# A change to a kernel

A Trainium2 kernel in Tile for eight cores. Each change is traced through the code before it is run; then its result is given, and at the end why.

## The inputs

From the reference program:

~~~python
kernel_name = 'mk_adaln_ffn_d2_seqx_r4_6e4a70'
~~~

The reference program's inputs, by name, type and shape, before any split over the cores:

~~~text
x: bfloat16 [64, 64, 256]
cond_512: bfloat16 [64, 128]
L0_cond_weight: bfloat16 [256, 256]
L0_cond_bias: bfloat16 [256]
L0_cond_affine_w: bfloat16 [256, 128]
L0_cond_affine_b: bfloat16 [256]
L0_ffn_w1: bfloat16 [1024, 256]
L0_ffn_conv_w: bfloat16 [1024, 1, 3]
L0_ffn_conv_b: bfloat16 [1024]
L0_ffn_w2: bfloat16 [256, 1024]
L1_cond_W_dec: bfloat16 [128, 7710]
L1_cond_b_dec: bfloat16 [7710]
L1_cond_V: bfloat16 [30, 256]
L1_ffn_W_fc: bfloat16 [1024, 256]
L1_ffn_ln_w: bfloat16 [1024]
L1_ffn_ln_b: bfloat16 [1024]
L1_ffn_W_proj: bfloat16 [256, 1024]
~~~

## The kernel

This version passes the check below.

~~~python
import contextlib
import numpy as np
import concourse.bass as bass
import concourse.tile as tile
from concourse import mybir
from concourse.kernels.custom_comms.operand import get_peer_info
from concourse.libnrt import ArmIdentity, PhysicalAddress
A = mybir.AluOpType
AF = mybir.ActivationFunctionType
DT = mybir.dt
BF, F32, F16, I16 = DT.bfloat16, DT.float32, DT.float16, DT.int16
PSUM = bass.MemoryType.PSUM
POOL, SP = mybir.EngineType.Pool, mybir.EngineType.SP
NARMS = 256
SCHEDULE = [
    (21, "ACT", -1, 0), (25, "PE", 0, 0), (2, "PE", 1, 0), (26, "ACT", -1, 0), (0, "PE", 2, 0), (4, "DVE", -1, 0),
    (11, "PE", 3, 0), (27, "POOL", -1, 0), (3, "ACT", -1, 0), (1, "DVE", -1, 0), (8, "PE", 4, 0), (12, "DVE", -1, 0),
    (40, "POOL", -1, 0), (111, "PE", 5, 0), (5, "PE", 6, 0), (78, "PE", 0, 0), (9, "ACT", -1, 0), (6, "DVE", -1, 0),
    (103, "PE", 2, 0), (13, "ACT", -1, 0), (86, "PE", 1, 0), (10, "DVE", -1, 0), (104, "ACT", -1, 0), (7, "DVE", -1, 0),
    (87, "DVE", -1, 0), (14, "PE", 6, 1), (79, "DVE", -1, 0), (88, "PE", 3, 0), (131, "POOL", -1, 0), (15, "ACT", -1, 0),
    (28, "PE", 4, 0), (22, "ACT", -1, 0), (80, "PE", 1, 0), (16, "DVE", -1, 0), (29, "DVE", -1, 0), (58, "PE", 2, 0),
    (24, "ACT", -1, 0), (105, "PE", 0, 0), (30, "DVE", -1, 0), (17, "POOL", -1, 0), (82, "PE", 6, 0), (31, "DVE", -1, 0),
    (90, "PE", 4, 0), (130, "POOL", -1, 0), (59, "ACT", -1, 0), (19, "ACT", -1, 0), (41, "DVE", -1, 0), (81, "PE", -1, 0),
    (83, "ACT", -1, 0), (89, "PE", -1, 0), (107, "PE", 2, 0), (91, "ACT", -1, 0), (42, "DVE", -1, 0), (106, "PE", -1, 0),
    (23, "ACT", -1, 0), (84, "DVE", -1, 0), (143, "PE", 6, 0), (129, "POOL", -1, 0), (43, "PE", 4, 0), (92, "DVE", -1, 0),
    (144, "ACT", -1, 0), (76, "PE", -1, 0), (85, "DVE", -1, 0), (53, "ACT", -1, 0), (32, "PE", 1, 0), (93, "DVE", -1, 0),
    (77, "PE", -1, 0), (54, "POOL", -1, 0), (33, "ACT", -1, 0), (94, "DVE", -1, 0), (34, "POOL", -1, 0), (75, "PE", -1, 0),
    (95, "DVE", -1, 0), (96, "DVE", -1, 0), (97, "DVE", -1, 0), (134, "PE", 3, 0), (112, "ACT", -1, 0), (99, "DVE", -1, 0),
    (137, "PE", 6, 0), (98, "DVE", -1, 0), (132, "POOL", -1, 0), (100, "DVE", -1, 0), (115, "PE", 4, 0), (135, "ACT", -1, 0),
    (101, "PE", 1, 0), (116, "DVE", -1, 0), (113, "PE", 5, 0), (138, "ACT", -1, 0), (102, "DVE", -1, 0), (114, "PE", -1, 0),
    (35, "PE", 3, 0), (133, "ACT", -1, 0), (108, "DVE", -1, 0), (136, "POOL", -1, 0), (150, "PE", 4, 0), (36, "DVE", -1, 0),
    (117, "DVE", -1, 0), (145, "PE", 1, 0), (37, "DVE", -1, 0), (109, "DVE", -1, 0), (128, "POOL", -1, 0), (156, "PE", 6, 0),
    (38, "DVE", -1, 0), (118, "DVE", -1, 0), (146, "ACT", -1, 0), (110, "DVE", -1, 0), (162, "PE", 2, 0), (151, "ACT", -1, 0),
    (39, "DVE", -1, 0), (139, "POOL", -1, 0), (119, "DVE", -1, 0), (44, "DVE", -1, 0), (147, "PE", 3, 0), (47, "ACT", -1, 0),
    (121, "DVE", -1, 0), (163, "DVE", -1, 0), (157, "ACT", -1, 0), (152, "PE", 5, 0), (140, "POOL", -1, 0), (120, "DVE", -1, 0),
    (45, "DVE", -1, 0), (148, "ACT", -1, 0), (122, "DVE", -1, 0), (124, "DVE", -1, 0), (46, "PE", 0, 0), (123, "DVE", -1, 0),
    (158, "PE", 1, 0), (153, "ACT", -1, 0), (125, "DVE", -1, 0), (149, "DVE", -1, 0), (20, "DVE", -1, 0), (55, "DVE", -1, 0),
    (126, "PE", 4, 0), (48, "DVE", -1, 0), (159, "ACT", -1, 0), (56, "POOL", -1, 0), (164, "PE", 2, 0), (154, "DVE", -1, 0),
    (127, "DVE", -1, 0), (155, "DVE", -1, 0), (168, "PE", 6, 0), (160, "DVE", -1, 0), (165, "ACT", -1, 0), (50, "DVE", -1, 0),
    (142, "SP", -1, 0), (185, "PE", 3, 0), (161, "DVE", -1, 0), (141, "SP", -1, 0), (51, "DVE", -1, 0), (169, "ACT", -1, 0),
    (173, "PE", 5, 0), (166, "DVE", -1, 0), (186, "ACT", -1, 0), (167, "DVE", -1, 0), (52, "PE", 0, 0), (170, "PE", 4, 0),
    (174, "ACT", -1, 0), (191, "DVE", -1, 0), (63, "DVE", -1, 0), (62, "DVE", -1, 0), (192, "PE", 1, 0), (187, "PE", 2, 0),
    (171, "ACT", -1, 0), (193, "DVE", -1, 0), (194, "DVE", -1, 0), (179, "PE", 6, 0), (196, "DVE", -1, 0), (195, "DVE", -1, 0),
    (198, "ACT", -1, 0), (172, "DVE", -1, 0), (188, "ACT", -1, 0), (197, "DVE", -1, 0), (64, "PE", 3, 0), (199, "PE", 5, 0),
    (180, "DVE", -1, 0), (175, "PE", 0, 0), (65, "ACT", -1, 0), (200, "ACT", -1, 0), (66, "POOL", -1, 0), (189, "DVE", -1, 0),
    (201, "POOL", -1, 0), (202, "DVE", -1, 0), (49, "PE", 1, 0), (181, "PE", 4, 0), (176, "ACT", -1, 0), (203, "DVE", -1, 0),
    (212, "DVE", -1, 0), (213, "POOL", -1, 0), (57, "ACT", -1, 0), (204, "DVE", -1, 0), (182, "ACT", -1, 0), (205, "DVE", -1, 0),
    (60, "PE", 2, 1), (177, "DVE", -1, 0), (214, "POOL", -1, 0), (206, "PE", 3, 0), (215, "DVE", -1, 0), (178, "DVE", -1, 0),
    (61, "ACT", -1, 0), (255, "ACT", -1, 0), (74, "POOL", -1, 0), (183, "DVE", -1, 0), (216, "DVE", -1, 0), (184, "DVE", -1, 0),
    (217, "PE", 6, 0), (207, "DVE", -1, 0), (190, "DVE", -1, 0), (67, "DVE", -1, 0), (223, "DVE", -1, 0), (208, "PE", 5, 0),
    (68, "DVE", -1, 0), (218, "DVE", -1, 0), (224, "PE", 0, 0), (209, "ACT", -1, 0), (69, "DVE", -1, 0), (225, "DVE", -1, 0),
    (219, "PE", 1, 0), (210, "PE", 4, 0), (71, "PE", 2, 0), (220, "ACT", -1, 0), (226, "DVE", -1, 0), (70, "PE", 3, 0),
    (227, "DVE", -1, 0), (211, "ACT", -1, 0), (228, "DVE", -1, 0), (230, "DVE", -1, 0), (221, "PE", 6, 0), (229, "DVE", -1, 0),
    (72, "DVE", -1, 0), (73, "ACT", -1, 0), (231, "PE", 5, 0), (257, "PE", 0, 0), (222, "DVE", -1, 0), (256, "POOL", -1, 0),
    (232, "ACT", -1, 0), (262, "PE", 1, 0), (258, "ACT", -1, 0), (281, "PE", 4, 0), (233, "DVE", -1, 0), (235, "POOL", -1, 0),
    (276, "PE", 2, 0), (263, "ACT", -1, 0), (234, "DVE", -1, 0), (261, "PE", 3, 0), (246, "POOL", -1, 0), (264, "ACT", -1, 0),
    (236, "DVE", -1, 0), (266, "PE", -1, 0), (237, "DVE", -1, 0), (244, "POOL", -1, 0), (277, "ACT", -1, 0), (245, "DVE", -1, 0),
    (238, "PE", 6, 0), (282, "ACT", -1, 0), (259, "DVE", -1, 0), (248, "DVE", -1, 0), (275, "POOL", -1, 0), (283, "ACT", -1, 0),
    (247, "DVE", -1, 0), (267, "DVE", -1, 0), (260, "PE", 5, 0), (265, "PE", -1, 0), (268, "DVE", -1, 0), (249, "PE", 0, 0),
    (278, "ACT", -1, 0), (271, "DVE", -1, 0), (269, "DVE", -1, 0), (239, "DVE", -1, 0), (270, "POOL", -1, 0), (279, "PE", 1, 0),
    (284, "PE", -1, 0), (240, "PE", 2, 0), (250, "DVE", -1, 0), (294, "POOL", -1, 0), (280, "PE", 4, 0), (241, "ACT", -1, 0),
    (272, "DVE", -1, 0), (251, "PE", 3, 0), (242, "PE", 5, 0), (285, "PE", -1, 0), (273, "POOL", -1, 0), (252, "DVE", -1, 0),
    (243, "DVE", -1, 0), (253, "PE", 6, 0), (295, "PE", 0, 0), (286, "ACT", -1, 0), (254, "DVE", -1, 0), (300, "PE", 2, 0),
    (287, "DVE", -1, 0), (296, "ACT", -1, 0), (18, "DVE", -1, 0), (314, "PE", 3, 0), (288, "DVE", -1, 0), (290, "DVE", -1, 0),
    (318, "PE", 5, 0), (289, "POOL", -1, 0), (301, "ACT", -1, 0), (299, "PE", 6, 0), (297, "DVE", -1, 0), (319, "ACT", -1, 0),
    (313, "POOL", -1, 0), (291, "DVE", -1, 0), (274, "SP", -1, 0), (304, "PE", -1, 0), (315, "ACT", -1, 0), (302, "DVE", -1, 0),
    (298, "PE", 1, 0), (292, "POOL", -1, 0), (305, "DVE", -1, 0), (303, "PE", -1, 0), (306, "DVE", -1, 0), (316, "PE", 0, 0),
    (309, "DVE", -1, 0), (320, "PE", -1, 0), (307, "DVE", -1, 0), (317, "PE", 4, 0), (322, "ACT", -1, 0), (323, "DVE", -1, 0),
    (308, "POOL", -1, 0), (321, "PE", -1, 0), (324, "DVE", -1, 0), (310, "DVE", -1, 0), (325, "POOL", -1, 0), (293, "SP", -1, 0),
    (326, "DVE", -1, 0), (311, "POOL", -1, 0), (327, "DVE", -1, 0), (328, "POOL", -1, 0), (312, "SP", -1, 0), (329, "SP", -1, 0),
]
class Plan:
    def __init__(self, start, known):
        self.ops, self.start, self.known = [], start, known
    def op(self, engs, r=(), w=(), ps=None, lat=None, bias=0):
        self.ops.append(dict(engs=engs, r=tuple(r), w=tuple(w), ps=ps, lat=lat))
    def order(self):
        return SCHEDULE
def input_shard_spec():
    b = ("core_a", "core_b", "hbm")
    return {
        "x": (b, None, None),
        "cond_512": (b, None),
        "L0_ffn_w1": (b, None),
        "L0_ffn_w2": (None, b),
        "L1_ffn_W_fc": (b, None),
        "L1_ffn_W_proj": (None, b),
        "L1_ffn_ln_w": (b,),
        "L1_ffn_ln_b": (b,),
    }
def _ranks():
    table = {}
    for k in range(NARMS):
        arm = ArmIdentity(k, n=NARMS)
        table[(arm.node_id_4, arm.logical)] = arm.pa
    return table
def kernel(tc: tile.TileContext, ins: dict, outs: list) -> None:
    nc = tc.nc
    out = outs[0]
    v, s, g, pe = nc.vector, nc.scalar, nc.gpsimd, nc.tensor
    ranks = _ranks()
    PE_, ACT, DVE = mybir.EngineType.PE, mybir.EngineType.Activation, mybir.EngineType.DVE
    with (
        tc.tile_pool(name="const", bufs=1) as cp,
        tc.tile_pool(name="spare", bufs=1, space=PSUM) as sp_,
        tc.manual_schedule(engines={PE_, ACT, DVE, POOL, SP}),
        contextlib.ExitStack() as es,
    ):
        pools = [es.enter_context(tc.tile_pool(name=f"ps{b}", bufs=1, space=PSUM)) for b in range(7)]
        def T(shape, dt, name):
            return cp.tile(shape, dt, name=name)
        def bank(b, shape, dt=F32):
            per = 512 if dt == F32 else 1024
            n = int(np.prod(shape[1:]))
            assert n <= per
            t = pools[b].tile([128, per], dt, name="ps")[0:shape[0], 0:n]
            if len(shape) == 3:
                t = t.rearrange("p (a b) -> p a b", b=shape[2])
            elif len(shape) == 4:
                t = t.rearrange("p (a b c) -> p a b c", b=shape[2], c=shape[3])
            return t
        aff = T([128, 2, 128], BF, "aff")
        cond = T([8, 128], BF, "cond")
        wt = T([128, 2, 256], BF, "wt")
        x = T([128, 4, 256], BF, "x")
        wsh = [T([128, 256], BF, f"wsh{i}") for i in range(4)]
        wds = T([128, 960], BF, "wds")
        wtail = T([128, 30], BF, "wtail")
        bds = T([64, 960], BF, "bds")
        Us = T([64, 960], BF, "Us")
        Uf = T([64, 960], F32, "Uf")
        landc = T([128, 8, 8], BF, "landc")
        udram = nc.dram_tensor("u_rows", [8, 8, 960], BF)
        V = T([30, 256], BF, "V")
        cw = T([128, 8, 3], BF, "cw")
        cb = T([128, 8], BF, "cb")
        lnw = T([128, 1], BF, "lnw")
        lnb = T([128, 1], BF, "lnb")
        affb = T([128, 2], BF, "affb")
        biasT = T([128, 2], BF, "biasT")
        bdec2 = T([30, 1], BF, "bdec2")
        landm = [T([1, 8, n], F32, f"landm{n}") for n in (1, 3)]
        land1 = T([128, 8, 256], BF, "land1")
        land2 = T([128, 8, 256], BF, "land2")
        land3 = T([128, 8, 386], BF, "land3")
        lands = T([128, 8, 4], F32, "lands")
        land = [T([128, 8, 256], BF, f"dst{t}") for t in range(4)]
        junk = T([128, 512], BF, "junk")
        epsd = T([128, 1], F32, "epsd")
        ident = T([128, 128], BF, "ident")
        identf = T([128, 128], F32, "identf")
        onesf = T([128, 128], F32, "onesf")
        onesb = T([128, 128], BF, "onesb")
        mhalf = T([128, 1], F32, "mhalf")
        lneps = T([128, 1], F32, "lneps")
        g2 = T([128, 3, 8, 128], BF, "g2")
        msq = T([128, 4], F32, "msq")
        Vp = T([128, 2, 128], BF, "Vp")
        U = T([128, 2, 8, 128], BF, "U")
        u256 = T([128, 8], F32, "u256")
        hpad = T([128, 8, 8, 66], BF, "hpad")
        diag = T([128, 8, 3, 128], BF, "diag")
        y = T([128, 4, 257], F32, "y")
        gt = T([128, 4, 8, 129], BF, "gt")
        pay = T([128, 386], BF, "pay")
        pw = T([128, 256], BF, "pw")
        csum = T([128, 4], F32, "csum")
        wide = T([128, 512], BF, "wide")
        nsync, nact, npool = nc.sync.dma_start, s.dma_start, g.dma_start
        nsync(wsh[0][:], ins["L0_ffn_w1"][:, :])
        nact(aff[:], ins["L0_cond_affine_w"][:, :].rearrange("(j p) w -> p j w", p=128))
        nsync(cond[:], ins["cond_512"][:, :])
        nact(wt[:], ins["L0_cond_weight"][:, :].rearrange("(j p) c -> p j c", p=128))
        nsync(affb[:], ins["L0_cond_affine_b"][:].rearrange("(j p) -> p j", p=128))
        nsync(x[:], ins["x"][:, :, :].rearrange("b s c -> (b s) c").rearrange("(t p) c -> p t c", p=128))
        nsync(wsh[1][:].rearrange("p (d h) -> p d h", d=2), ins["L0_ffn_w2"][:, :].rearrange("(d p) h -> p d h", p=128))
        nsync(wsh[2][:], ins["L1_ffn_W_fc"][:, :])
        nsync(wsh[3][:].rearrange("p (d h) -> p d h", d=2), ins["L1_ffn_W_proj"][:, :].rearrange("(d p) h -> p d h", p=128))
        nsync(V[:], ins["L1_cond_V"][:, :])
        nsync(lnw[:], ins["L1_ffn_ln_w"][:].rearrange("(p o) -> p o", o=1))
        nsync(lnb[:], ins["L1_ffn_ln_b"][:].rearrange("(p o) -> p o", o=1))
        nsync(cb[:], ins["L0_ffn_conv_b"][:].rearrange("(j p) -> p j", p=128))
        nsync(bdec2[:], ins["L1_cond_b_dec"][7680:7710].rearrange("(p o) -> p o", o=1))
        nsync(wtail[:], ins["L1_cond_W_dec"][:, 7680:7710])
        rank = nc.sync.partition_id()
        nsync(wds[:], ins["L1_cond_W_dec"][:, bass.ds(rank * 960, 960)])
        nsync(bds[:], ins["L1_cond_b_dec"][bass.ds(rank * 960, 960)].rearrange("(o c) -> o c", o=1).to_broadcast([64, 960]))
        v.memset(epsd[:], 1e-8)
        v.memset(wide[:], 0.0)
        s.activation(junk[0:1, 0:1], epsd[0:1, :], AF.Sqrt)
        g.memset(ident[:], 0.0)
        g.affine_select(out=ident[:], in_=ident[:], compare_op=A.not_equal, fill=1.0, base=0, pattern=[[-1, 128]], channel_multiplier=1)
        cc_ = es.enter_context(tc.collective(
            replica_groups=[list(range(8))],
            shared_outs=[l[:] for l in [*landm, landc, land1, land2, land3, lands, *land]] + [udram[:, :, :]], sems=13))
        npool(biasT[:], ins["L0_cond_bias"][:].rearrange("(j p) -> p j", p=128))
        npool(cw[:], ins["L0_ffn_conv_w"][:, :, :].rearrange("(j p) o k -> p j (o k)", p=128))
        v.memset(onesf[:], 1.0)
        v.memset(onesb[:], 1.0)
        v.memset(mhalf[:], -0.5)
        v.memset(hpad[:].rearrange("p j b s -> p (j b) s")[:, :, 0:66:65], 0.0)
        v.memset(Vp[:], 0.0)
        v.memset(u256[:], 0.0)
        v.memset(gt[:, :, :, 128:129], 1.0)
        v.memset(y[:, :, 256:257], 1e-5)
        v.memset(pay[:, 384:386], 1.0)
        v.memset(lneps[:], 1e-5)
        spare = sp_.tile([128, 512], F32, name="spare")
        def filler():
            pe.matmul(spare[:], lhsT=wide[:, 0:128], rhs=wide[:], start=True, stop=True)
        PS = {}
        plan = Plan(
            {"PE": 12320, "ACT": 11660, "DVE": 9800, "POOL": 12000, "SP": 16500},
            dict(w0=11550, cond=11850, aff=11950, wt=12850, affb=13000, x=13300, biasT=14100, w1=14400, w2=14600, w3=15400, cw=15100, V=15500,
                 lnw=15600, lnb=15700, cb=16200, bd2=16400, wtail=16600, wds=18600, bds=19000, idle0=17100, idle1=17100, idle2=17100, ident=9350))
        op = plan.op
        gain = float(1.0 / np.sqrt(128).astype(np.float32))
        def one(eng, dur, fn, **kw):
            op({eng: (dur, fn)}, **kw)
        affT = T([128, 2, 128], BF, "affT")
        condT = T([128, 8], BF, "condT")
        wT = T([128, 2, 256], BF, "wT")
        wsq = T([128, 2, 256], BF, "wsq")
        st = T([128, 2, 8], F32, "st")
        st2 = T([128, 2, 8], BF, "st2")
        affbf = T([128, 2], F32, "affbf")
        cbf = T([128, 8], F32, "cbf")
        absacc = T([128, 4], F32, "absacc")
        msend = T([128, 4], F32, "msend")
        ms = T([128, 4], F32, "ms")
        mr = T([128, 4], F32, "mr")
        junk2 = T([128, 256], BF, "junk2")
        lnf = T([128, 2], F32, "lnf")
        qi4 = T([128, 4, 256], I16, "qi4")
        q4 = T([128, 4, 256], BF, "q4")
        w1s = T([128, 256], BF, "w1s")
        w2s = T([128, 256], BF, "w2s")
        fs = T([128, 2, 128], BF, "fs")
        xmT = T([128, 2, 8, 64], BF, "xmT")
        dsq = T([128, 2, 8], F32, "dsq")
        dcoT = T([128, 4, 8], BF, "dcoT")
        Ds = T([128, 4, 256], F32, "Ds")
        xq = T([128, 4, 256], BF, "xq")
        xqT = T([128, 2, 4, 128], BF, "xqT")
        am = T([128, 4], F32, "am")
        sc = T([128, 4], F32, "sc")
        sd = T([128, 4], F32, "sd")
        qi = T([128, 4, 256], I16, "qi")
        def tr_many(dst, srcs, idn=None):
            for d, a in zip(dst, srcs):
                pe.transpose(d, a, ident[:] if idn is None else idn)
        one("PE", 116, lambda: pe.transpose(PS["pcond"], cond[:], ident[0:8, 0:8]), r=["cond", "ident"], ps=("pcond", [128, 8], BF))
        op({"DVE": (69, lambda: v.tensor_copy(condT[:], PS["pcond"])), "ACT": (60, lambda: s.copy(condT[:], PS["pcond"]))}, r=["pcond"], w=["condT"])
        def share(k, dst, src, n=16):
            cc_.remote_dma_broadcast_einops(dst[:], src, remote_sem=cc_.sems[k], repeat="R p f -> S p R f")
            cc_.wait_inc(cc_.sems[k], n, acquire=[dst[:]])
        one("PE", 220, lambda: [pe.transpose(PS["paff"][:, j, :], aff[:, j, :], ident[:]) for j in range(2)], r=["aff", "ident"], ps=("paff", [128, 2, 128], BF))
        op({"DVE": (198, lambda: v.tensor_copy(affT[:], PS["paff"])), "ACT": (264, lambda: s.copy(affT[:], PS["paff"]))}, r=["paff"], w=["affT"])
        op({"DVE": (70, lambda: v.tensor_copy(affbf[:], affb[:])), "ACT": (60, lambda: s.copy(affbf[:], affb[:]))}, r=["affb"], w=["affbf"])
        one("PE", 50, lambda: [pe.matmul(PS["pst"][:, j, :], lhsT=affT[:, j, :], rhs=condT[:], start=True, stop=True) for j in range(2)], r=["affT", "condT"], ps=("pst", [128, 2, 8], F32))
        def f_st():
            for j in range(2):
                v.tensor_scalar(st[:, j, :], PS["pst"][:, j, :], gain, affbf[:, j:j + 1], A.mult, A.add)
        one("DVE", 266, f_st, r=["pst", "affbf"], w=["st"])
        one("DVE", 85, lambda: v.tensor_tensor(st2[:], st[:], st[:], A.mult), r=["st"], w=["st2"])
        for cc in range(2):
            one("PE", 214, lambda cc=cc: [pe.transpose(PS[f"pwt{cc}"][:, oc * 128:(oc + 1) * 128], wt[:, oc, cc * 128:(cc + 1) * 128], ident[:]) for oc in range(2)],
                r=["wt", "ident"], ps=(f"pwt{cc}", [128, 256], BF))
            sq = lambda cc=cc: s.square(wsq[:, cc, :], PS[f"pwt{cc}"])
            cp_ = lambda cc=cc: v.tensor_copy(wT[:, cc, :], PS[f"pwt{cc}"])
            if cc == 0:
                one("ACT", 264, sq, r=["pwt0"], w=["wsq", "wsq0"])
                one("DVE", 198, cp_, r=["pwt0", "wsq0"], w=["wT"])
            else:
                one("DVE", 198, cp_, r=["pwt1"], w=["wT", "wT1"])
                one("ACT", 264, sq, r=["pwt1", "wT1"], w=["wsq"])
        def f_sumsq():
            for oc in range(2):
                for cc in range(2):
                    pe.matmul(PS["psq"][:, oc, :], lhsT=wsq[:, cc, oc * 128:(oc + 1) * 128], rhs=st2[:, cc, :], start=cc == 0, stop=cc == 1)
        one("PE", 108, f_sumsq, r=["wsq", "st2"], ps=("psq", [128, 2, 8], F32))
        one("ACT", 158, lambda: s.activation(dsq[:], PS["psq"], AF.Sqrt, bias=epsd[:]), r=["psq"], w=["dsq"])
        def f_dco():
            with nc.allow_low_precision(reason="bf16 matmul operand"):
                v.reciprocal(dcoT[:, 0:2, :], dsq[:])
        one("DVE", 169, f_dco, r=["dsq"], w=["dcoT"])
        fb = lambda e: e.tensor_tensor(dcoT[:, 2:4, :], dsq[:], biasT[:].unsqueeze(2).to_broadcast([128, 2, 8]), A.mult)
        op({"DVE": (85, lambda: fb(v)), "POOL": (130, lambda: fb(g))}, r=["dsq", "biasT"], w=["bcoT"])
        one("DVE", 135, lambda: v.tensor_copy(identf[:], ident[:]), r=["ident"], w=["identf"], bias=-3000)
        op({"DVE": (73, lambda: v.tensor_copy(cbf[:], cb[:])), "ACT": (60, lambda: s.copy(cbf[:], cb[:]))}, r=["cb"], w=["cbf"])
        def f_lnf(cp_):
            cp_(lnf[:, 0:1], lnw[:])
            cp_(lnf[:, 1:2], lnb[:])
        op({"DVE": (140, lambda: f_lnf(v.tensor_copy)), "ACT": (120, lambda: f_lnf(s.copy))}, r=["lnw", "lnb"], w=["lnf"])
        def f_abs(i):
            return lambda: s.activation(junk2[:], wsh[i][:], AF.Abs, accum_out=absacc[:, i:i + 1])
        for i in range(4):
            one("ACT", 400, f_abs(i), r=[f"w{i}"], w=[f"abs{min(i, 1)}"])
        for k in range(2):
            i0, n = ((0, 1), (1, 3))[k]
            one("PE", 420 if k == 0 else 217, lambda i0=i0, n=n, k=k: pe.matmul(PS[f"pms{k}"], lhsT=onesf[:], rhs=absacc[:, i0:i0 + n], start=True, stop=True), r=[f"abs{k}"], ps=(f"pms{k}", [128, n], F32))
            one("ACT", 53, lambda i0=i0, n=n, k=k: s.mul(msend[:, i0:i0 + n], PS[f"pms{k}"], 2.0 ** -18), r=[f"pms{k}"], w=[f"msend{k}"])
            one("POOL", 60, lambda i0=i0, n=n, k=k: share(k, landm[k], msend[0:1, i0:i0 + n]), r=[f"msend{k}"], w=[f"landm{k}"], lat=2000)
            one("PE", 220 if k == 0 else 265, lambda n=n, k=k: pe.matmul(PS[f"pmr{k}"], lhsT=onesf[0:1, :], rhs=landm[k][:].rearrange("p r n -> p (r n)"), start=True, stop=True),
                r=[f"landm{k}"], ps=(f"pmr{k}", [128, 8 * n], F32))
            w_ = ms[:, i0:i0 + n]
            one("DVE", 66 if k == 0 else 95, lambda w_=w_, n=n, k=k: v.tensor_reduce(w_, PS[f"pmr{k}"].rearrange("p (r n) -> p n r", n=n), mybir.AxisListType.X, A.add), r=[f"pmr{k}"], w=[f"msa{k}"])
            one("DVE", 66, lambda k=k: v.tensor_scalar(ms[:, k:k + 1], ms[:, k:k + 1], 1e-5, None, A.max), r=[f"msa{k}"], w=[f"ms{k}", f"msb{k}"])
            if k:
                one("DVE", 66, lambda: v.tensor_scalar(ms[:, 2:4], ms[:, 2:4], 1e-6, None, A.add), r=["msa1"], w=["msb1"])
            one("DVE", 80, lambda w_=w_, i0=i0, n=n: v.reciprocal(mr[:, i0:i0 + n], w_), r=[f"msb{k}"], w=[f"mr{k}"])
        one("POOL", 60, lambda: share(9, landc, condT[:]), r=["condT"], w=["landc"], lat=2500, bias=-2000)
        for i in range(4):
            op({"DVE": (263, lambda i=i: v.tensor_scalar(qi4[:, i, :], wsh[i][:], mr[:, i:i + 1], None, A.mult)),
                "ACT": (400, lambda i=i: s.activation(qi4[:, i, :], wsh[i][:], AF.Identity, scale=mr[:, i:i + 1]))}, r=[f"mr{min(i, 1)}", f"w{i}"], w=[f"qi4{i}"])
            one("DVE", 196, lambda i=i: v.tensor_scalar(q4[:, i, :], qi4[:, i, :], -1.0, 1.0, A.max, A.min), r=[f"qi4{i}"], w=[f"q{i}"])
            one("PE", 241 if i == 0 else 132, lambda i=i: [pe.transpose(PS[f"pq{i}"][:, d, :], q4[:, i, d * 128:(d + 1) * 128], ident[:]) for d in range(2)], r=[f"q{i}"], ps=(f"pq{i}", [128, 2, 128], BF))
        two = lambda fa, fd, da, dd, **kw: op({"ACT": (da, fa), "DVE": (dd, fd)}, **kw)
        flat = lambda i: PS[f"pq{i}"].rearrange("p d q -> p (d q)")
        two(lambda: s.copy(w1s[:], flat(0)), lambda: v.tensor_copy(w1s[:], flat(0)), 264, 198, r=["pq0"], w=["w1s"])
        one("POOL", 60, lambda: share(2, land1, w1s[:]), r=["w1s"], w=["land1"], lat=2600)
        two(lambda: s.copy(w2s[:], flat(1)), lambda: v.tensor_copy(w2s[:], flat(1)), 264, 198, r=["pq1"], w=["w2s"])
        one("POOL", 60, lambda: share(3, land2, w2s[:]), r=["w2s"], w=["land2"], lat=2600)
        fsf = fs[:].rearrange("p d q -> p (d q)")
        two(lambda: s.copy(fsf, flat(2)), lambda: v.tensor_copy(fsf, flat(2)), 264, 198, r=["pq2"], w=["fs"])
        one("PE", 80, lambda: [pe.transpose(PS["pV"][:, cc, :], V[:, cc * 128:(cc + 1) * 128], ident[0:30, 0:30]) for cc in range(2)], r=["V"], ps=("pV", [128, 2, 30], BF))
        op({"DVE": (96, lambda: v.tensor_copy(Vp[:, :, 0:30], PS["pV"])), "ACT": (105, lambda: s.copy(Vp[:, :, 0:30], PS["pV"]))}, r=["pV"], w=["Vp"])
        one("PE", 140, lambda: [pe.matmul(PS["pG"], lhsT=Vp[:, cc, :], rhs=fs[:, cc, :], start=cc == 0, stop=cc == 1) for cc in range(2)], r=["Vp", "fs"], ps=("pG", [128, 128], F32))
        two(lambda: s.copy(pay[:, 0:128], PS["pG"]), lambda: v.tensor_copy(pay[:, 0:128], PS["pG"]), 158, 198, r=["pG"], w=["pay"])
        op({"DVE": (258, lambda: v.tensor_scalar(pay[:, 128:384], flat(3), lnf[:, 0:1], None, A.mult)), "ACT": (358, lambda: s.activation(pay[:, 128:384], flat(3), AF.Identity, scale=lnf[:, 0:1]))}, r=["pq3", "lnf"], w=["pw", "pay"])
        op({"DVE": (258, lambda: v.tensor_scalar(pw[:], flat(3), lnf[:, 1:2], None, A.mult)), "ACT": (358, lambda: s.activation(pw[:], flat(3), AF.Identity, scale=lnf[:, 1:2]))}, r=["pq3", "lnf"], w=["pw"])
        one("PE", 90, lambda: [pe.matmul(PS["pcs"][:, c:c + 1], lhsT=(pay[:, 128:384] if c < 2 else pw)[:, c % 2 * 128:c % 2 * 128 + 128], rhs=onesb[:, 0:1], start=True, stop=True) for c in range(4)], r=["pw"], ps=("pcs", [128, 4], F32))
        op({"ACT": (53, lambda: s.copy(csum[:], PS["pcs"])), "DVE": (66, lambda: v.tensor_copy(csum[:], PS["pcs"]))}, r=["pcs"], w=["csum"])
        one("POOL", 60, lambda: share(12, lands, csum[:]), r=["csum"], w=["lands"], lat=2300)
        bc = T([128, 4], F32, "bc")
        bh = T([128, 2, 4], BF, "bh")
        one("DVE", 100, lambda: v.tensor_reduce(bc[:], lands[:].rearrange("p r n -> p n r"), mybir.AxisListType.X, A.add), r=["lands"], w=["bc"])
        one("DVE", 66, lambda: v.tensor_copy(bh[:, 0, :], bc[:]), r=["bc"], w=["bh", "bh0"])
        one("DVE", 66, lambda: v.tensor_tensor(bh[:, 1, :], bc[:], bh[:, 0, :], A.subtract), r=["bh0"], w=["bh"])
        C = T([128, 256], F32, "C")
        for k, name in enumerate("BC"):
            def f_bv(name=name, k=k):
                for c in range(2):
                    for q in range(2):
                        pe.matmul(PS["pv" + name][:, c * 128:(c + 1) * 128], lhsT=bh[:, q, 2 * k + c:2 * k + c + 1].to_broadcast([128, 128]), rhs=ident[:], start=q == 0, stop=q == 1)
            one("PE", 264, f_bv, r=["bh"], ps=("pv" + name, [128, 256], F32))
        B = T([128, 256], F32, "B")
        two(lambda: s.copy(B[:], PS["pvB"]), lambda: v.tensor_copy(B[:], PS["pvB"]), 264, 331, r=["pvB"], w=["B"])
        two(lambda: s.copy(C[:], PS["pvC"]), lambda: v.tensor_copy(C[:], PS["pvC"]), 264, 331, r=["pvC"], w=["C"])
        one("POOL", 60, lambda: share(4, land3, pay[:]), r=["pay"], w=["land3"], lat=3700)
        for i in range(3):
            one("PE", 427, filler, r=[f"idle{i}"], w=[f"warm{i}"])
        def per_batch(dst, t, c, start):
            for q in range(2):
                for oc in range(2):
                    pe.matmul(dst[q * 64:(q + 1) * 64, oc * 128:(oc + 1) * 128], lhsT=dcoT[:, c + oc, 2 * t + q:2 * t + q + 1].to_broadcast([128, 64]), rhs=ident[:], start=start, stop=start or oc == 1)
        for h in range(2):
            for t in (2 * h, 2 * h + 1):
                one("PE", 136 if t else 214, lambda t=t: [pe.transpose(PS[f"pxt{t}"][:, cc, :], x[:, t, cc * 128:(cc + 1) * 128], ident[:]) for cc in range(2)], r=["x", "ident"], ps=(f"pxt{t}", [128, 2, 128], BF))
                def f_xm(t=t):
                    for cc in range(2):
                        for q in range(2):
                            s.activation(xmT[:, cc, 2 * t + q, :], PS[f"pxt{t}"][:, cc, q * 64:(q + 1) * 64], AF.Identity, scale=st[:, cc, 2 * t + q:2 * t + q + 1])
                op({"DVE": (335, lambda t=t: v.tensor_tensor(
                    xmT[:, :, 2 * t:2 * t + 2, :], PS[f"pxt{t}"].rearrange("p c (b s) -> p c b s", s=64),
                    st[:, :, 2 * t:2 * t + 2].unsqueeze(3).to_broadcast([128, 2, 2, 64]), A.mult)), "ACT": (800, f_xm)}, r=[f"pxt{t}", "st"], w=[f"xmT{t}"])
                def f_xw(t=t):
                    for cc in range(2):
                        pe.matmul(PS[f"py{t}"], lhsT=xmT[:, cc, 2 * t:2 * t + 2, :].rearrange("p b s -> p (b s)"), rhs=wT[:, cc, :], start=cc == 0, stop=False)
                one("PE", 216, f_xw, r=[f"xmT{t}", "wT"], ps=(f"py{t}", [128, 256], F32))
                one("PE", 112 if t < 2 else 214, lambda t=t: per_batch(PS[f"py{t}"], t, 2, False), r=["bcoT", "ident"], w=[f"py{t}"])
                one("PE", 112 if t < 2 else 214, lambda t=t: per_batch(PS[f"pd{t}"], t, 0, True), r=["dcoT", "ident"], ps=(f"pd{t}", [128, 256], F32))
                op({"ACT": (264, lambda t=t: s.copy(Ds[:, t, :], PS[f"pd{t}"])), "DVE": (331, lambda t=t: v.tensor_copy(Ds[:, t, :], PS[f"pd{t}"]))}, r=[f"pd{t}"], w=[f"Ds{t}"])
                one("DVE", 335, lambda t=t: v.tensor_tensor(y[:, t, 0:256], PS[f"py{t}"], Ds[:, t, :], A.mult), r=[f"py{t}", f"Ds{t}"], w=[f"y{t}"])
                one("DVE", 336, lambda t=t: v.tensor_reduce(am[:, t:t + 1], y[:, t, :], mybir.AxisListType.X, A.max, apply_absolute_value=True), r=[f"y{t}"], w=[f"am{h}"])
            one("DVE", 66, lambda h=h: v.tensor_scalar(am[:, 2 * h:2 * h + 2], am[:, 2 * h:2 * h + 2], 1.0 / 127, 256.0 / 127, A.mult, A.min), r=[f"am{h}"], w=[f"ams{h}"])
            one("DVE", 70, lambda h=h: v.reciprocal(sc[:, 2 * h:2 * h + 2], am[:, 2 * h:2 * h + 2]), r=[f"ams{h}"], w=[f"sc{h}"])
            one("DVE", 66, lambda h=h: v.tensor_scalar(sd[:, 2 * h:2 * h + 2], am[:, 2 * h:2 * h + 2], ms[:, 0:1], None, A.mult), r=[f"ams{h}", "ms0"], w=[f"sd{h}"])
            for i in range(2):
                t = 2 * h + i
                one("DVE", 263, lambda t=t: v.tensor_scalar(qi[:, t, :], y[:, t, 0:256], sc[:, t:t + 1], 127.0, A.mult, A.min), r=[f"y{t}", f"sc{h}"], w=[f"qi{t}"])
                one("DVE", 196, lambda t=t: v.tensor_scalar(xq[:, t, :], qi[:, t, :], -127.0, sd[:, t:t + 1], A.max, A.mult), r=[f"qi{t}", f"sd{h}"], w=[f"xq{h}"])
            def f_xqt(h=h):
                for i in range(2):
                    for cc in range(2):
                        pe.transpose(PS[f"pxq{h}"][:, cc, i, :], xq[:, 2 * h + i, cc * 128:(cc + 1) * 128], ident[:])
            one("PE", 310 if h == 0 else 264, f_xqt, r=[f"xq{h}"] + (["warm0", "warm1", "warm2"] if h == 0 else []), ps=(f"pxq{h}", [128, 2, 2, 128], BF))
            xd = xqT[:, :, 2 * h:2 * h + 2, :]
            two(lambda h=h, xd=xd: s.copy(xd, PS[f"pxq{h}"]), lambda h=h, xd=xd: v.tensor_copy(xd, PS[f"pxq{h}"]), 478, 331, r=[f"pxq{h}"], w=[f"xqT{h}"])
        def diag_part(j0, j1):
            n = (j1 - j0) * 3
            g.affine_select(
                out=diag[:, j0:j1].rearrange("p j k q -> p (j k) q"), in_=cw[:, j0:j1].rearrange("p j k -> p (j k)").unsqueeze(2).to_broadcast([128, n, 128]),
                compare_op=A.is_equal, fill=0.0, base=0, pattern=[[0, n], [-1, 128]], channel_multiplier=1)
        for jj in range(4):
            one("POOL", 830, lambda jj=jj: diag_part(2 * jj, 2 * jj + 2), r=["cw"], w=[f"diag{jj}"])
        one("POOL", 1335, lambda: g.memset(U[:, :, :, 30:128], 0.0), w=["Upad"], bias=-4000)
        one("ACT", 1380, lambda: s.activation(junk[0:1, 0:1], epsd[0:1, :], AF.Silu), r=["dsq"], w=["tsilu"], lat=0)
        for i in range(2):
            one("PE", 355 if i == 0 else 355, lambda i=i: pe.matmul(PS[f"pu{i}"], lhsT=landc[:].rearrange("p r b -> p (r b)"), rhs=wds[:, i * 480:(i + 1) * 480], start=True, stop=True), r=["landc", "wds"], ps=(f"pu{i}", [64, 480], F32))
            op({"DVE": (569, lambda i=i: v.tensor_copy(Uf[:, i * 480:(i + 1) * 480], PS[f"pu{i}"])), "ACT": (450, lambda i=i: s.copy(Uf[:, i * 480:(i + 1) * 480], PS[f"pu{i}"]))}, r=[f"pu{i}"], w=[f"Uf{i}"])
            one("POOL", 1080, lambda i=i: g.tensor_tensor(Us[:, i * 480:(i + 1) * 480], Uf[:, i * 480:(i + 1) * 480], bds[:, i * 480:(i + 1) * 480], A.add), r=[f"Uf{i}", "bds"], w=["Us"])
        def u_share():
            inc = cc_.remote_dma_broadcast_einops(udram[:, :, :], Us[:], remote_sem=cc_.sems[10], rearrange="R (S b) f -> S b R f")
            cc_.wait_inc(cc_.sems[10], inc, acquire=[udram[:, :, :]])
        one("POOL", 60, u_share, r=["Us"], w=["udram"], lat=3000)
        for c in range(2):
            one("SP", 400, lambda c=c: nsync(U[:, c, :, 0:30], udram[:, 4 * c:4 * c + 4, :].rearrange("b r (i k) -> (r i) b k", k=30)), r=["udram", "Upad"], w=["U"], lat=2600)
        bd2f = T([30, 1], F32, "bd2f")
        one("PE", 91, lambda: pe.matmul(PS["pu2"], lhsT=wtail[:], rhs=condT[:], start=True, stop=True), r=["wtail", "condT"], ps=("pu2", [30, 8], F32))
        def f_u2(alt):
            if alt:
                s.copy(bd2f[:], bdec2[:])
                s.activation(u256[0:30, :], PS["pu2"], AF.Identity, bias=bd2f[:])
            else:
                v.tensor_copy(bd2f[:], bdec2[:])
                v.tensor_scalar(u256[0:30, :], PS["pu2"], bd2f[:], None, A.add)
        op({"DVE": (330, lambda: f_u2(0)), "ACT": (377, lambda: f_u2(1))}, r=["pu2", "bd2"], w=["u256"])
        hs = [T([128, 8, 256], BF, f"hs{h}") for h in range(2)]
        M = [T([128, 2, 256], BF, f"M{h}") for h in range(2)]
        ab = [T([128, 2, 256], BF, f"ab{n}") for n in range(8)]
        mm = [T([128, 256], BF, f"mm{h}") for h in range(2)]
        amx = [T([128, 2], F32, f"amx{h}") for h in range(2)]
        sch = [T([128, 2], F32, f"sch{h}") for h in range(2)]
        shl = [T([128, 2, 2], BF, f"shl{h}") for h in range(2)]
        s2 = [T([128, 2], F32, f"s2{h}") for h in range(2)]
        scB = [T([128, 256], F32, f"scB{h}") for h in range(2)]
        hqi = [T([128, 8, 256], I16, f"hqi{h}") for h in range(2)]
        hq = [T([128, 8, 256], BF, f"hq{h}") for h in range(2)]
        x1 = T([128, 4, 256], BF, "x1")
        x1c = T([128, 4, 256], F32, "x1c")
        x1T = T([128, 2, 4, 128], BF, "x1T")
        zT = T([128, 4, 128], BF, "zT")
        for n in range(8):
            h, jj = n // 4, n % 4
            def f_ffn1(n=n, h=h, jj=jj):
                for i in range(2):
                    for cc in range(2):
                        pe.matmul(PS[f"pf{n}"][:, i, :], lhsT=land1[:, 2 * jj + i, cc * 128:(cc + 1) * 128], rhs=xqT[:, cc, 2 * h:2 * h + 2, :].rearrange("p t q -> p (t q)"), start=cc == 0, stop=cc == 1)
            one("PE", 524, f_ffn1, r=["land1", f"xqT{h}"], ps=(f"pf{n}", [128, 2, 256], F32))
            hd = hpad[:, 2 * jj:2 * jj + 2, 4 * h:4 * h + 4, 1:65]
            sv = lambda n=n: PS[f"pf{n}"].rearrange("p i (b q) -> p i b q", q=64)
            two(lambda hd=hd, sv=sv: s.copy(hd, sv()), lambda hd=hd, sv=sv: v.tensor_copy(hd, sv()), 478, 598, r=[f"pf{n}"], w=[f"hp{n}"])
            def f_conv(n=n, h=h, jj=jj):
                for i in range(2):
                    j = 2 * jj + i
                    for k in range(3):
                        pe.matmul(PS[f"pc{n}"][:, i, :].rearrange("p (b q) -> p b q", q=64), lhsT=diag[:, j, k, :], rhs=hpad[:, j, 4 * h:4 * h + 4, k:k + 64], start=k == 0, stop=k == 2)
            one("PE", 786, f_conv, r=[f"hp{n}", f"diag{jj}"], ps=(f"pc{n}", [128, 2, 256], F32))
            def f_silu(n=n, h=h, jj=jj):
                for i in range(2):
                    j = 2 * jj + i
                    s.activation(hs[h][:, j, :], PS[f"pc{n}"][:, i, :], AF.Silu, bias=cbf[:, j:j + 1])
            one("ACT", 716, f_silu, r=[f"pc{n}", "tsilu", "cbf"], w=[f"hs{n}"])
            if jj == 0:
                one("DVE", 202, lambda h=h: v.tensor_scalar(M[h][:].bitcast(I16), hs[h][:, 0:2, :].bitcast(I16), 0x7FFF, None, A.bitwise_and), r=[f"hs{n}"], w=[f"M{n}"])
            else:
                one("DVE", 202, lambda n=n, h=h, jj=jj: v.tensor_scalar(ab[n][:].bitcast(I16), hs[h][:, 2 * jj:2 * jj + 2, :].bitcast(I16), 0x7FFF, None, A.bitwise_and), r=[f"hs{n}"], w=[f"ab{n}"])
                one("DVE", 335, lambda n=n, h=h: v.tensor_tensor(M[h][:], M[h][:], ab[n][:], A.max), r=[f"ab{n}", f"M{n - 1}"], w=[f"M{n}"])
        for h in range(2):
            one("DVE", 202, lambda h=h: v.tensor_tensor(mm[h][:], M[h][:, 0, :], M[h][:, 1, :], A.max), r=[f"M{4 * h + 3}"], w=[f"mm{h}"])
            one("PE", 130, lambda h=h: [pe.transpose(PS[f"pmm{h}"][:, t, :], mm[h][:, t * 128:(t + 1) * 128], ident[:]) for t in range(2)], r=[f"mm{h}"], ps=(f"pmm{h}", [128, 2, 128], BF))
            one("DVE", 340, lambda h=h: v.tensor_reduce(amx[h][:], PS[f"pmm{h}"], mybir.AxisListType.X, A.max), r=[f"pmm{h}"], w=[f"amx{h}"])
            one("DVE", 66, lambda h=h: v.tensor_scalar(amx[h][:], amx[h][:], 1.0 / 127, 1e-5 / 127, A.mult, A.max), r=[f"amx{h}"], w=[f"amc{h}"])
            def f_high(h=h):
                with nc.allow_low_precision(reason="high half"):
                    v.reciprocal(shl[h][:, 0, :], amx[h][:])
            one("DVE", 70, lambda h=h: v.reciprocal(sch[h][:], amx[h][:]), r=[f"amc{h}"], w=[f"scf{h}"])
            one("DVE", 70, f_high, r=[f"amc{h}"], w=[f"sch{h}", f"sca{h}"])
            one("DVE", 66, lambda h=h: v.tensor_tensor(shl[h][:, 1, :], sch[h][:], shl[h][:, 0, :], A.subtract), r=[f"scf{h}", f"sca{h}"], w=[f"sch{h}"])
            op({"DVE": (66, lambda h=h: v.tensor_scalar(s2[h][:], amx[h][:], ms[:, 1:2], None, A.mult)), "ACT": (150, lambda h=h: s.activation(s2[h][:], amx[h][:], AF.Identity, scale=ms[:, 1:2]))}, r=[f"amc{h}", "ms1"], w=[f"s2{h}"])
            one("PE", 240, lambda h=h: [pe.matmul(PS[f"pscb{h}"][:, t, :], lhsT=shl[h][:, q, t:t + 1].to_broadcast([128, 128]), rhs=ident[:], start=q == 0, stop=q == 1) for t in range(2) for q in range(2)],
                r=[f"sch{h}", "ident"], ps=(f"pscb{h}", [128, 2, 128], F32))
            two(lambda h=h: s.copy(scB[h][:], PS[f"pscb{h}"].rearrange("p t q -> p (t q)")), lambda h=h: v.tensor_copy(scB[h][:], PS[f"pscb{h}"].rearrange("p t q -> p (t q)")), 264, 331,
                r=[f"pscb{h}"], w=[f"scB{h}"])
            for i in range(2):
                t, tok = 2 * h + i, slice(i * 128, i * 128 + 128)
                for c, (j0, j1) in enumerate(((0, 3), (3, 6), (6, 8))):
                    f = lambda e, h=h, tok=tok, j0=j0, j1=j1: e.tensor_tensor(hqi[h][:, j0:j1, tok], hs[h][:, j0:j1, tok], scB[h][:, tok].unsqueeze(1).to_broadcast([128, j1 - j0, 128]), A.mult)
                    k = (j1 - j0) * 128
                    op({"DVE": (70 + int(1.04 * k), lambda f=f: f(v)), "POOL": (30 + int(2.2 * k), lambda f=f: f(g))}, r=[f"scB{h}"] + [f"hs{4 * h + q}" for q in range(4)], w=[f"hqi{t}_{c}"])
                for j0, j1 in ((0, 3), (3, 8)):
                    one("DVE", 70 + int(0.26 * (j1 - j0) * 128), lambda h=h, tok=tok, j0=j0, j1=j1: v.tensor_scalar(hq[h][:, j0:j1, tok], hqi[h][:, j0:j1, tok], -127.0, 127.0, A.max, A.min),
                        r=[f"hqi{t}_0"] if j0 == 0 else [f"hqi{t}_1", f"hqi{t}_2"], w=[f"hq{t}"])
                def f_ffn2(t=t, h=h, tok=tok):
                    for j in range(8):
                        pe.matmul(PS[f"pf2{t}"], lhsT=hq[h][:, j, tok], rhs=land2[:, j, :], start=j == 0, stop=j == 7)
                one("PE", 1048, f_ffn2, r=[f"hq{t}", "land2"], ps=(f"pf2{t}", [128, 256], F32))
                one("DVE", 396, lambda t=t, h=h, i=i: v.scalar_tensor_tensor(x1[:, t, :], PS[f"pf2{t}"], s2[h][:, i:i + 1], x[:, t, :], A.mult, A.add), r=[f"pf2{t}", f"s2{h}", "x"], w=[f"x1{t}"])
                one("PE", 130, lambda t=t: [pe.transpose(PS[f"px1{t}"][:, cc, :], x1[:, t, cc * 128:(cc + 1) * 128], ident[:]) for cc in range(2)], r=[f"x1{t}"], ps=(f"px1{t}", [128, 2, 128], BF))
                two(lambda t=t: s.copy(x1T[:, :, t, :], PS[f"px1{t}"]), lambda t=t: v.tensor_copy(x1T[:, :, t, :], PS[f"px1{t}"]), 264, 198, r=[f"px1{t}"], w=[f"x1T{t}"])
                def f_z(t=t):
                    for q in range(2):
                        for cc in range(2):
                            pe.matmul(PS[f"pz{t}"][:, q, :], lhsT=U[:, cc, 2 * t + q, :], rhs=x1T[:, cc, t, q * 64:(q + 1) * 64], start=cc == 0, stop=cc == 1)
                one("PE", 132, f_z, r=["U", f"x1T{t}"], ps=(f"pz{t}", [128, 2, 64], F32))
                def f_za(t=t):
                    for q in range(2):
                        s.activation(zT[:, t, q * 64:(q + 1) * 64], PS[f"pz{t}"][:, q, :], AF.Identity, bias=u256[:, 2 * t + q:2 * t + q + 1])
                op({"DVE": (202, lambda t=t: v.tensor_tensor(zT[:, t, :].rearrange("k (b s) -> k b s", s=64), PS[f"pz{t}"], u256[:, 2 * t:2 * t + 2].unsqueeze(2).to_broadcast([128, 2, 64]), A.add)), "ACT": (400, f_za)},
                    r=[f"pz{t}", "u256"], w=[f"zT{t}"])
        o = T([128, 4, 256], BF, "o")
        nmu = T([128, 4], F32, "nmu")
        gq = T([128, 4], F32, "gq")
        e_ = T([128, 4, 256], F32, "e")
        gd = T([128, 128], F32, "gd")
        var = T([128, 4], F32, "var")
        rstd = T([128, 4], F32, "rstd")
        one("ACT", 1380, lambda: s.activation(junk[0:1, 0:1], epsd[0:1, :], AF.Gelu), r=[f"hs{n}" for n in range(8)], w=["tgelu"], lat=0)
        rows = out[:, :, :].rearrange("b s c -> (b s) c").rearrange("(r t p) c -> p r t c", t=4, p=128)
        def send(t):
            for arm in tc.SwitchCoreId([POOL], n=NARMS):
                r, node = arm.logical % 8, arm.node_id_4
                base = arm.logical - r
                root = ranks[(node, base)]
                if r:
                    peer = get_peer_info(arm.pa, root)
                    cc_.remote_dma(land[t][:, r, :], o[:, t, :], remote_sem=cc_.sems[5 + t], pid=peer.peer_pid,
                                   routing_id=peer.peer_routing_id, dma_engine_mask=peer.peer_dma_mask,
                                   local_sem=cc_.sems[11] if t == 3 else None)
                    if t == 3:
                        cc_.wait_inc(cc_.sems[11], peer.peer_dma_mask.bit_count(), acquire_for_writing=[o[:, t, :]], block_collective=True)
                else:
                    if t == 0:
                        cc_.wait_entry_barrier(synchronizes=[l[:] for l in land])
                    inc = sum(get_peer_info(ranks[(node, base + q)], arm.pa).peer_dma_mask.bit_count() for q in range(1, 8))
                    cc_.wait_inc(cc_.sems[5 + t], inc, acquire=[land[t][:]])
        def store(t):
            for arm in tc.SwitchCoreId([SP], n=NARMS):
                if arm.logical % 8 == 0:
                    nc.sync.dma_start(rows[:, 0, t, :], o[:, t, :])
                    nc.sync.dma_start(rows[:, 1:8, t, :], land[t][:, 1:8, :])
        for t in range(4):
            one("POOL", 630, lambda t=t: g.tensor_tensor(x1c[:, t, :], x1[:, t, :], C[:], A.add), r=[f"x1{t}", "C"], w=[f"x1c{t}"])
            for a in range(2):
                def f_fc(t=t, a=a):
                    for i in range(4):
                        pe.matmul(PS[f"pg{t}{a}"][:, i, :], lhsT=land3[:, 4 * a + i, 0:128], rhs=zT[:, t, :], start=True, stop=True)
                one("PE", 260, f_fc, r=["land3", f"zT{t}"], ps=(f"pg{t}{a}", [128, 4, 128], F32))
                one("ACT", 478, lambda t=t, a=a: s.activation(gt[:, t, 4 * a:4 * a + 4, 0:128], PS[f"pg{t}{a}"], AF.Gelu), r=[f"pg{t}{a}", "tgelu"], w=[f"gt{t}{a}"])
                def f_proj(t=t, a=a):
                    for j in range(4 * a, 4 * a + 4):
                        pe.matmul(PS[f"pp{t}"][:, 0:257], lhsT=gt[:, t, j, 0:128], rhs=land3[:, j, 128:385], start=j == 0, stop=j == 7)
                def f_gram(t=t, a=a):
                    for j in range(4 * a, 4 * a + 4):
                        pe.matmul(PS[f"pq2{t}"], lhsT=gt[:, t, j, 0:128], rhs=gt[:, t, j, :], start=j == 0, stop=j == 7)
                if t < 3:
                    gv, qv = gt[:, t, 4 * a:4 * a + 4, 0:128], g2[:, t, 4 * a:4 * a + 4, :]
                    op({"ACT": (520, lambda gv=gv, qv=qv: s.square(qv, gv)), "DVE": (335, lambda gv=gv, qv=qv: v.tensor_tensor(qv, gv, gv, A.mult)),
                        "POOL": (1150, lambda gv=gv, qv=qv: g.tensor_tensor(qv, gv, gv, A.mult))}, r=[f"gt{t}{a}"], w=[f"g2{t}{a}"])
                    def f_stat(t=t, a=a):
                        for j in range(4 * a, 4 * a + 4):
                            pe.matmul(PS[f"pq2{t}"][:, 0:1], lhsT=g2[:, t, j, :], rhs=onesb[:, 0:1], start=j == 0, stop=j == 7)
                    stat = (88, f_stat, [f"g2{t}{a}"], 1)
                else:
                    stat = (268, f_gram, [f"gt{t}{a}"], 129)
                if a == 0:
                    one("PE", stat[0], stat[1], r=stat[2], ps=(f"pq2{t}", [128, stat[3]], F32))
                    one("PE", 524, f_proj, r=[f"gt{t}0", "land3"], ps=(f"pp{t}", [128, 258], F32))
                else:
                    one("PE", stat[0], stat[1], r=stat[2], w=[f"pq2{t}"])
                    one("PE", 528, f_proj, r=[f"gt{t}1", "land3"], w=[f"pp{t}"])
            if t < 3:
                op({"DVE": (66, lambda t=t: v.tensor_scalar(nmu[:, t:t + 1], PS[f"pp{t}"][:, 256:257], -(2.0 ** -10), None, A.mult)), "ACT": (53, lambda t=t: s.mul(nmu[:, t:t + 1], PS[f"pp{t}"][:, 256:257], -(2.0 ** -10)))}, r=[f"pp{t}"], w=[f"mu{t}"])
                one("DVE", 130, lambda t=t: v.scalar_tensor_tensor(msq[:, t:t + 1], nmu[:, t:t + 1], nmu[:, t:t + 1], lneps[:], A.mult, A.subtract), r=[f"mu{t}"], w=[f"msq{t}"])
                one("DVE", 70, lambda t=t: v.scalar_tensor_tensor(var[:, t:t + 1], PS[f"pq2{t}"], 2.0 ** -10, msq[:, t:t + 1], A.mult, A.subtract), r=[f"pq2{t}", f"msq{t}"], w=[f"var{t}"])
            else:
                op({"DVE": (66, lambda t=t: v.tensor_scalar(nmu[:, t:t + 1], PS[f"pq2{t}"][:, 128:129], -(2.0 ** -10), None, A.mult)), "ACT": (53, lambda t=t: s.mul(nmu[:, t:t + 1], PS[f"pq2{t}"][:, 128:129], -(2.0 ** -10)))}, r=[f"pq2{t}"], w=[f"mu{t}"])
                one("DVE", 270, lambda t=t: v.tensor_tensor_reduce(gd[:], PS[f"pq2{t}"][:, 0:128], identf[:], 2.0 ** -10, 1e-5, A.mult, A.add, gq[:, t:t + 1]), r=[f"pq2{t}", "identf"], w=[f"gq{t}"])
                one("DVE", 130, lambda t=t: v.scalar_tensor_tensor(var[:, t:t + 1], nmu[:, t:t + 1], nmu[:, t:t + 1], gq[:, t:t + 1], A.mult, A.subtract, reverse1=True), r=[f"gq{t}", f"mu{t}"], w=[f"var{t}"])
            one("POOL", 505, lambda t=t: g.tensor_tensor(rstd[:, t:t + 1], var[:, t:t + 1], mhalf[:], A.pow), r=[f"var{t}"], w=[f"rstd{t}"])
            one("DVE", 396, lambda t=t: v.scalar_tensor_tensor(e_[:, t, :], B[:], nmu[:, t:t + 1], PS[f"pp{t}"][:, 0:256], A.mult, A.add), r=[f"pp{t}", f"mu{t}", "B"], w=[f"e{t}"])
            one("DVE", 396, lambda t=t: v.scalar_tensor_tensor(o[:, t, :], e_[:, t, :], rstd[:, t:t + 1], x1c[:, t, :], A.mult, A.add), r=[f"e{t}", f"rstd{t}", f"x1c{t}"], w=[f"o{t}"])
            one("POOL", 450, lambda t=t: send(t), r=[f"o{t}"] + ([f"sent{t - 1}"] if t in (1, 2) else []), w=[f"sent{t}"], lat=1750)
            one("SP", 1100, lambda t=t: store(t), r=[f"sent{t}"] + ([f"stored{t - 1}"] if t else []), w=[f"stored{t}"], lat=0)
        for _ in range(7):
            filler()
        for k, eng, b, fill in plan.order():
            op = plan.ops[k]
            for _ in range(fill):
                filler()
            if op["ps"]:
                PS[op["ps"][0]] = bank(b, op["ps"][1], op["ps"][2])
            op["engs"][eng][1]()
~~~

## The check

Each version is built for the chip and then run in the instruction-level simulator with its race detector on. The run must end, and the outputs must be finite and agree with the reference within bounds. A version can fail by a data race, a semaphore race, a deadlock, NaN or inf, wrong values, a read of memory that it has not written, or a refusal by the build. The simulator fills memory that was never written with NaN and refuses most reads of bytes that still belong to an earlier tile. Tile gives a tile its slot at its first write; tiles of one tag take their slots in the order in which the code first writes them, while other ready work may be reordered; a deadlock over slots is found when the kernel is built.

## Change 1, to the kernel above

~~~diff
--- before.py
+++ after.py
@@ -517,9 +517,11 @@
                     peer = get_peer_info(arm.pa, root)
                     cc_.remote_dma(land[t][:, r, :], o[:, t, :], remote_sem=cc_.sems[5 + t], pid=peer.peer_pid,
                                    routing_id=peer.peer_routing_id, dma_engine_mask=peer.peer_dma_mask,
-                                   local_sem=cc_.sems[11] if t == 3 else None)
-                    if t == 3:
-                        cc_.wait_inc(cc_.sems[11], peer.peer_dma_mask.bit_count(), acquire_for_writing=[o[:, t, :]], block_collective=True)
+                                   local_sem=cc_.sems[11] if t == 2 else None)
+                    if t == 2:
+                        cc_.wait_inc(cc_.sems[11], peer.peer_dma_mask.bit_count() - 1, acquire_for_writing=[o[:, t, :]])
+                    elif t == 3:
+                        cc_.wait_inc(cc_.sems[11], 1, acquire_for_writing=[o[:, 2, :]], block_collective=True)
                 else:
                     if t == 0:
                         cc_.wait_entry_barrier(synchronizes=[l[:] for l in land])
~~~

### Trace

1. The diff has one hunk, inside `send(t)`, on the sender arm `if r:`.
   - `local_sem=cc_.sems[11]` moves from the t = 3 transfer to the t = 2 transfer.
   - At t = 2 a new wait is added on `sems[11]` for `peer.peer_dma_mask.bit_count() - 1`, acquiring `o[:, t, :]`, without `block_collective`.
   - At t = 3 the wait becomes 1, acquires `o[:, 2, :]` and keeps `block_collective=True`.
   - No bank, pool tag or shape changes. `sems[5 + t]` keeps its use.

2. Order of the four sends on POOL. Counting the ops back from the end, the sends are 273, 292, 311 and 328, and the stores are 274, 293, 312 and 329. In `SCHEDULE` they stand as (273, "POOL"), (292, "POOL"), (311, "POOL"), (328, "POOL"). So t = 0, 1, 2, 3 run in order on one queue, and both new waits come after the t = 2 transfer was issued. The t = 3 wait follows the t = 2 wait. No wait precedes its own producer.

3. Totals on `sems[11]`. Write n for `peer.peer_dma_mask.bit_count()`. In the passing code one transfer adds n and one wait takes n.
   - After the change: t = 0 and t = 1 pass `None` and add nothing; t = 2 adds n and waits for n − 1; t = 3 passes `None`, adds nothing and waits for 1.
   - The sum of waits is n − 1 + 1 = n, equal to the sum of increments. If `wait_inc` counts on from the previous wait, the second wait reaches n. Every increment arrives without help from another core's later action, so neither wait starves. Deadlock is closed by the `local_sem=cc_.sems[11] if t == 2 else None` line together with these counts.

4. Who supplies the n increments? The kernel counts one per set bit of the DMA mask, both here and in the root's `inc = sum(... .bit_count() for q in range(1, 8))`. The Trainium skill's DMA page says that a DMA's engines finish independently, each posting its own +1 after its own data, and that an intermediate count does not tell which bytes are done.
   - With n = 16 as an example, the t = 2 wait needs 15 of 16 increments. Engine 0 may be the last to finish, or engine 15, or any other. Sixteen different sets of 15 increments can release this wait.
   - Does some line fix which engine is last? No line in `send` orders one engine against another, and the same page states that nothing orders DMAs across the engines.

5. Does the second wait repair it? The wait for 1 at t = 3 brings the total to n, so after it all reads of `o[:, 2, :]` by that transfer are known to be done. That repairs the data side late, but does not change the first wait: at value n − 1 it is still met by differing increments, and the remaining one is not ordered with it. The condition of a semaphore race is present at the t = 2 wait.

6. Is there a data race on `o[:, 2, :]`? The first wait declares the slice free for writing while one engine may still read it. The writers of `o` are `v.scalar_tensor_tensor(o[:, t, :], ...)`, one per t on its own slice. No later op writes `o[:, 2, :]`, so no bytes are actually overwritten.

7. Is `o[:, 3, :]` or its landing left uncovered? The t = 3 transfer now has no local semaphore, as t = 0 and t = 1 have none. The root still waits on `cc_.sems[5 + t]` for all 7 senders, with `acquire=[land[t][:]]`, before `store(3)`, which runs after `sent3`. Nothing rewrites `o[:, 3, :]`. The output values are therefore unaffected.

8. Could n be 1? Then n − 1 would be 0, and no count would lie part-way through the increment. The value comes from `get_peer_info`, which is not printed. A mask with a bit count, summed over peers, points to several engines. Whether the simulator posts the increments singly or as one addition is also not printed; a single addition would let the version through.

9. Weighing. Values, memory, operand legality and termination all hold. The one fault is the wait for n − 1 of n independent engine increments at t = 2. It does not depend on timing elsewhere: any order of completions leaves the releasing set undetermined. The forecast is that the race detector reports a semaphore race on `sems[11]`, with a pass as the remaining possibility.

Verdict before the run: it fails with a semaphore race (chance of passing: 17 in 100).

### Result

The version failed with a semaphore race.

~~~text
concourse.bass_interp.WorkerRaceCondition: Worker process crashed during simulation: 5 (exit code 1), 6 (exit code 1), 7 (exit code 1), 8 (exit code 1)
Worker 5 raised bass_rust.SemaphoreRace: Pool (I-5212) waits for semaphore $112 collective_11_88 >= 7, which can be met part-way through Pool (I-1660) (incremented it to 8): on hardware the wait may pass before all of it has landed.
(The other workers' errors are in this exception's `raised`, and on stderr.)
~~~

## Why change 1 failed

Another version passed the same check. Against the failing version (the hunks that bear on the fault; one other is left out):

~~~diff
--- before.py
+++ after.py
@@ -192,7 +192,7 @@
         g.affine_select(out=ident[:], in_=ident[:], compare_op=A.not_equal, fill=1.0, base=0, pattern=[[-1, 128]], channel_multiplier=1)
         cc_ = es.enter_context(tc.collective(
             replica_groups=[list(range(8))],
-            shared_outs=[l[:] for l in [*landm, landc, land1, land2, land3, lands, *land]] + [udram[:, :, :]], sems=13))
+            shared_outs=[l[:] for l in [*landm, landc, land1, land2, land3, lands, *land]] + [udram[:, :, :]], sems=14))
         npool(biasT[:], ins["L0_cond_bias"][:].rearrange("(j p) -> p j", p=128))
         npool(cw[:], ins["L0_ffn_conv_w"][:, :, :].rearrange("(j p) o k -> p j (o k)", p=128))
         v.memset(onesf[:], 1.0)
@@ -517,11 +517,10 @@
                     peer = get_peer_info(arm.pa, root)
                     cc_.remote_dma(land[t][:, r, :], o[:, t, :], remote_sem=cc_.sems[5 + t], pid=peer.peer_pid,
                                    routing_id=peer.peer_routing_id, dma_engine_mask=peer.peer_dma_mask,
-                                   local_sem=cc_.sems[11] if t == 2 else None)
-                    if t == 2:
-                        cc_.wait_inc(cc_.sems[11], peer.peer_dma_mask.bit_count() - 1, acquire_for_writing=[o[:, t, :]])
-                    elif t == 3:
-                        cc_.wait_inc(cc_.sems[11], 1, acquire_for_writing=[o[:, 2, :]], block_collective=True)
+                                   local_sem=cc_.sems[{1: 11, 2: 13}[t]] if t in (1, 2) else None)
+                    if t == 3:
+                        for q, slot in ((1, 11), (2, 13)):
+                            cc_.wait_inc(cc_.sems[slot], peer.peer_dma_mask.bit_count(), acquire_for_writing=[o[:, q, :]], block_collective=True)
                 else:
                     if t == 0:
                         cc_.wait_entry_barrier(synchronizes=[l[:] for l in land])
~~~

At t = 2 the sender passes `local_sem=cc_.sems[11] if t == 2 else None`, so that one transfer adds its whole count to the semaphore. The message gives that count as 8. The `wait_inc` call that follows announces `peer.peer_dma_mask.bit_count() - 1`, which is 7. A wait for 7 can therefore be met part-way through the one instruction that brings the semaphore to 8. The rule comes from the message: "on hardware the wait may pass before all of it has landed". The DMA page agrees: engines finish independently, and an intermediate count does not say which bytes are done. Announcing 1 more at t = 3 does not change the wait at 7.

The t = 2 announcement itself executes nothing, since it lacks `block_collective=True`, and no later line writes `o[:, 2, :]`. The message does not name what issued the Pool wait.

The repair's second hunk gives transfers t = 1 and t = 2 a semaphore each and waits for the full `bit_count()`; `sems=14` makes slot 13 exist. No partial threshold remains, so this cures the fault.

On a chip nothing printed would be harmed, since the source slice is never rewritten and the remaining count is announced at t = 3: only the checker objects.

The trace in hindsight. The forecast was right, and step 4 decided it: n − 1 of n engine increments can be any of several sets. The message puts n at 8, so the waits are 7 and then 1, totalling 8; the n = 16 in step 4 was only an example. One reading is wrong: steps 2 to 5 and 9 treat the t = 2 call as a wait that runs there, but without `block_collective` it only declares a count, and the wait for 7 is issued later. The threshold that those steps judge is still the one reported.

Step 3 rested on "If `wait_inc` counts on from the previous wait"; each call does declare a further gain. Step 8 left two doubts open. The result settles both: n is 8, not 1, and the checker treats one instruction's increment as landing in parts. Step 7's missing local semaphore for t = 3 is also in the passing version, where it passed. Step 6 holds: no later op writes `o[:, 2, :]`.

To carry over. When a change edits the count in a wait on a DMA's completion semaphore, compare each threshold with the full increment of the transfer behind it; a correct sum over several waits does not excuse a threshold that falls inside one transfer's increment.
